# A change to a kernel

A Trainium2 kernel in Tile. Each change is traced through the code before it is run; then its result is given, and at the end why.

## The inputs

From the reference program:

~~~python
kernel_name = 'mk_cond_resid_d4_seqx_r4_9d0153'
~~~

The reference program's inputs, by name, type and shape:

~~~text
x: float32 [32, 64, 1024]
itok_B_78_3631: int32 [32]
itok_B_0_15: int32 [32]
itok_B_1_14: int32 [32]
itok_B_2_6: int32 [32]
L0_cond_log_dt: float32 [64]
L0_cond_C: float32 [64, 64, 2]
L0_cond_log_A_real: float32 [64, 64]
L0_cond_A_imag: float32 [64, 64]
L0_cond_D: float32 [64]
L1_cond_weight: float32 [16, 1024, 1024]
L2_cond_weight: float32 [16, 1024, 1024]
L3_cond_W_gate: float32 [2752, 1024]
L3_cond_W_up: float32 [2752, 1024]
L3_cond_W_down: float32 [1024, 2752]
L3_cond_A_gate: float32 [1, 16, 16, 1024]
L3_cond_B_gate: float32 [1, 16, 2752, 16]
L3_cond_A_up: float32 [1, 16, 16, 1024]
L3_cond_B_up: float32 [1, 16, 2752, 16]
L3_cond_A_down: float32 [1, 16, 16, 2752]
L3_cond_B_down: float32 [1, 16, 1024, 16]
~~~

## The kernel

This version passes the check below. Parts that the changes do not touch are left out, as marked.

~~~python
# ... lines 1 to 4 stand in the diff
from concourse import mybir
from concourse._compat import with_exitstack
F32 = mybir.dt.float32
I32 = mybir.dt.int32
AF = mybir.ActivationFunctionType
# ... lines 10 to 15 stand in the diff
NS = 64
KT = L // P
NCK = 4
BC = B // NCK
TC = BC * H
F = 2752
FM = F // (2 * P)
FH = FM * P
REST = P // 2
BLOCKS = ((0, 2), (2, 6), (6, FM))
MB = 4
MG = 2
NG = FM // MG
EARLY = 16
# ... lines 30 to 36 stand in the diff
QP = KQ * P
# ... lines 38 to 45 stand in the diff
KROW = P + L
TWO_PI = 2.0 * math.pi
MAGIC = 1.5 * 2.0**23
C1 = 6.28125
C2 = float(int((TWO_PI - C1) * 2.0**20) / 2.0**20)
# ... lines 51 to 54 left out
CO_LVAL = 0
# ... lines 56 to 64 left out
def kernel_body(
# ... lines 66 to 73 left out
    ids_lora: bass.AP,
    w1: bass.AP,
    w2: bass.AP,
    wg: bass.AP,
    wu: bass.AP,
    wd: bass.AP,
    ag: bass.AP,
    au: bass.AP,
    ad: bass.AP,
    bgu: bass.AP,
# ... lines 84 to 89 stand in the diff
    nc = tc.nc
    cpool = ctx.enter_context(tc.tile_pool(name="cpool", bufs=1))
    xpool = ctx.enter_context(tc.tile_pool(name="xpool", bufs=2))
    wpool = ctx.enter_context(tc.tile_pool(name="wpool", bufs=ROTATING))
    psum = ctx.enter_context(
        tc.tile_pool(name="psum", bufs=8, space=bass.MemoryType.PSUM)
    )
    dpool = ctx.enter_context(
        tc.tile_pool(name="dpool", bufs=1, space=bass.MemoryType.DRAM)
    )
    def ps_tile(name):
        return psum.tile([P, 512], F32, tag="ps", name=name)
# ... lines 102 to 104 left out
        return xpool.tile([P, KT, TC], F32, tag="x", name=f"x{c}")
    ctx.enter_context(tc.manual_schedule(engines={PE}))
    place = x_tile("_early")
    xs = [x_tile(0)]
# ... lines 109 to 137 left out
        wt = early.pop(0) if own else wpool.tile([P, L], F32, tag="w", name=name)
        w = (w1, w2)[layer]
        load = nc.sync.dma_start(wt, w[bass.ds(e, 1), kt].rearrange("e p f -> p (e f)"))
        return wt, load.ins
    own = {3 * i + 2 for i in range(len(early))}
    held = {}
    def first_weights():
        rotating = [k for k in range(3 * len(early)) if k not in own][:ROTATING]
        last, at_ = [], None
        for k in sorted([*own, *rotating]):
            layer, b = list(layers(0))[k // KT]
            if at_ != k // KT:
                at_, e = k // KT, adapter_id(layer, b, last)
# ... lines 151 to 153 left out
    def weights():
        k = 0
        for layer, b in (at_ for c in range(NCK) for at_ in layers(c)):
            e = None
            for kt in range(KT):
                if k in held:
                    yield held.pop(k)
                else:
                    if e is None:
                        e = adapter_id(layer, b, loads)
                        loads.append(None)
                    wt, loads[-1] = load_weight(e, layer, b, kt, False)
                    yield wt
                k += 1
    stream = weights()
    before = first_weights()
    def fetch(ha):
        for _ in range(FIRST_LOADS if ha == 0 else 1):
            next(before, None)
    convolution(tc, cst, consts, xt, xf, ssm, lens, xs[0], cd, ps_tile, fetch)
# ... lines 174 to 180 stand in the diff
            with tc.issue_after(done_first[0]):
                nc.sync.dma_start(xs[c], xt[:, c])
        n = H // HA // 4
        for q in quarters:
            t = wpool.tile([P, n * HA, KT * BC], F32, tag="w", name=f"cv{c}_{q}")
            with tc.issue_after(done_first[0]):
                nc.sync.dma_start(
                    t.rearrange("p i k -> p (i k)"),
                    cd[c - 1, :, q * n : (q + 1) * n].rearrange("p g e -> p (g e)"),
# ... lines 190 to 200 stand in the diff
    nc.vector.tensor_scalar(
        rowf, il, float(R), cst[:, CO_R : CO_R + 1], ALU.mult, ALU.add
    )
    rows_half = cpool.tile([P, NCK, 2], I32, tag="rowh", name="rows_half")
    nc.vector.tensor_copy(rows_half.rearrange("p c t -> p (c t)"), rowf[:, NCK:])
    rows = cpool.tile([P, NCK, FM + 1], I32, tag="rows", name="rows")
    for c in range(NCK):
        nc.vector.tensor_scalar(
            rows[:, c, :],
            cst[:, CO_OFF : CO_OFF + FM + 1],
            rowf[:, c : c + 1],
# ... lines 212 to 218 stand in the diff
        for kt in range(KT):
            wt = next(stream)
            for s in range(2):
                for i in range(4):
                    nc.tensor.matmul(
                        acc[i * S : (i + 1) * S, s * 256 : (s + 1) * 256],
                        xs[c][:, kt, lo + s * S : lo + (s + 1) * S],
                        wt[:, i * 256 : (i + 1) * 256],
                        start=(kt == 0 and s == 0),
# ... lines 228 to 230 left out
        y = ypool.tile([P, 512], F32, tag="y", name=f"y{layer}_{b}")
        nc.vector.transpose(y, acc)
        cols = xs[c][:, :, lo : lo + H].rearrange("p k (s t) -> p k s t", t=S)
        nc.vector.tensor_add(cols, cols, y.rearrange("p (s k t) -> p k s t", s=2, t=S))
    def adapters(c):
        for layer, b in layers(c):
            yield adapter(layer, b)
    for _ in adapters(0):
# ... lines 239 to 244 stand in the diff
        nc.gpsimd.indirect_dma_start(
            out=t,
            out_offset=None,
            in_=table,
            in_offset=bass.IndirectOffsetOnAxis(ap=at_, axis=0),
        )
    def b_rows(c, piece):
        t = gpool.tile([P, 4, P], F32, tag="bgu", name=f"bgu_{c}_{piece}")
        gather(t.rearrange("p g f -> p (g f)"), bgu, rows[:, c, piece : piece + 1])
        return t
    apool = ctx.enter_context(
        tc.tile_pool(name="apool", bufs=MB // MG, side="right", reuse_waits="tile")
    )
    phase = ExitStack()
    ctx.enter_context(phase)
    qpool = [phase.enter_context(
        tc.tile_pool(name="qpool", bufs=1, side="right", reuse_waits="tile")
    )]
# ... lines 263 to 270 stand in the diff
                    after.enter_context(tc.issue_after(cols[-4]))
                e = nc.values_load(
                    ids_sb[0:1, 2 * B + c * BC + b : 2 * B + c * BC + b + 1],
                    engines=[POOL],
                    min_val=0,
                    max_val=NE - 1,
                )
            load = nc.gpsimd.dma_start(
# ... lines 279 to 287 stand in the diff
        tms[name] = hpool.tile([P, 2 * H], F32, tag=f"tm_{name}", name=f"tm_{name}")
    rest1 = hpool.tile([P, TC], F32, tag="rest1", name="rest1")
    rest2 = hpool.tile([P, 2, TH], F32, tag="rest2", name="rest2")
    def pair(j):
        return slice(2 * R * j, 2 * R * (j + 1))
    def low_rank(at, n, x_of, name):
        ps = ps_tile(f"pl_{name}")[:, : 2 * H]
# ... lines 295 to 305 left out
    def low_rank_down(at, acts, name, tv, last):
        v = gpool.tile([P, 2 * H], F32, tag="tv", name=f"tv_{name}", bufs=2)
        ps = low_rank(at, len(acts), lambda i: acts[i], name)
# ... lines 309 to 316 left out
    def expand(bt, name, groups):
        banks = [ps_tile(f"pe{j}_{name}") for j in range(BC // 2)]
        n = max(at_ for _, at_ in groups) + 1
        for g, (table, at_) in enumerate(groups):
            for j, ps in enumerate(banks):
                nc.tensor.matmul(
                    ps[:, at_ * 2 * H : (at_ + 1) * 2 * H],
                    bt[pair(j), g],
                    tms[table][pair(j)],
                    start=(g == 0),
                    stop=True,
# ... lines 328 to 339 stand in the diff
        nc.vector.tensor_sub(s3, a11, a21)
        nc.vector.tensor_sub(s4, a12, s2)
        return a11, a12, s4, a22, s1, s2, s3
    def stationary(w, n, s):
# ... lines 344 to 351 stand in the diff
        nc.vector.tensor_sub(t3, b22, b12)
        nc.vector.tensor_sub(t4, b21, t2)
# ... lines 354 to 376 stand in the diff
                [wts[m][1] for m in range(MG)],
                [sts[m][:, 0:2] for m in range(MG)],
                [sts[m][:, 2:3] for m in range(MG)],
            ][q]
            n = 1 if q == 3 else 2
            t = qpool[0].tile([P, 2, 4, KQ, P], F32, tag="kept", name=f"kept{q}_{name}", bufs=2)
            a11, a12, a21, a22 = (
                src[m][:, :, k * KQ : (k + 1) * KQ, :] for m in range(MG) for k in range(2)
            )
            sides(a11, a12, a21, a22, *(t[:, :n, i] for i in range(4)))
            nc.gpsimd.dma_start(
                sums[2 * gi + g][2 * q : 2 * q + n].rearrange("j p e -> p j e"),
                t[:, :n].rearrange("p j i k f -> p j (i k f)"),
            )
        def kept_parts():
            d = parts[2 * gi + g]
            for lo, n, at_ in ((0, 1, [wts[m][1][:, 0:1] for m in range(MG)]), (1, 3, sts)):
                to = d[lo : lo + n].rearrange("j p e -> p j e")
                nc.gpsimd.dma_start(
                    to[:, :, : 2 * QP], at_[0][:, :n].rearrange("p j k f -> p j (k f)")
                )
                nc.gpsimd.dma_start(
                    to[:, :, 2 * QP :],
                    at_[1][:, :n, KQ:].rearrange("p j k f -> p j (k f)"),
                )
        for m in range(MG):
            ws = sides_of[m]
            def product(ps, j, start):
                for kt in range(KH):
                    nc.tensor.matmul(
                        ps,
                        ws[j][:, kt, :],
                        xb[j][:, kt, :],
                        start=start and kt == 0,
                        stop=kt == KH - 1,
                        skip_group_check=True,
                    )
            pa, pb, pc = (ps_tile(f"pf{i}_{name}_{m}")[:, :TH] for i in range(3))
# ... lines 415 to 464 stand in the diff
                        nc.tensor.matmul(
                            ps[:, to * TQ : (to + 1) * TQ],
                            w[i][:, k, :],
                            xb[:, j, SLOT[i], k, :],
                            start=start and k == 0 and to == 0,
                            stop=k == KQ - 1,
# ... lines 471 to 496 stand in the diff
            ]
        def quarter(t):
            return [
                t[:, i, :, q * TH : (q + 1) * TH].rearrange("p m (q n) -> p m q n", q=2)
                for i in (0, 1)
                for q in (0, 1)
            ]
# ... lines 504 to 581 stand in the diff
            for t in (0, 1)
        ]
        if c == 0:
            xd = qpool[0].tile([P, 7, KH, TH], F32, tag="xd", name=f"xd_{c}")
            for i, q in enumerate((0, 2, 3)):
                nc.scalar.copy(xd[:, 4 + i], xq[q])
            xb = moving(*xq, *(xd[:, i] for i in range(4)))
            return (xd[:, 4], xd[:, 5], xd[:, 6], *xb[3:])
        xd = qpool[0].tile([P, 7, 7, KQ, TQ], F32, tag="xd", name=f"xd_{c}")
        def q_of(k, t):
            q = xq[2 * k + t].rearrange("p (k s) (t n) -> p k t s n", k=2, t=2)
# ... lines 593 to 640 stand in the diff
                wl = gpool.tile([P, 2, 2, L // 2], F32, tag="lt", name=f"wl_{c}", bufs=1)
                for t in (0, 1):
                    wl_t = wl[:, t].rearrange("p i f -> p (i f)")
# ... lines 644 to 694 stand in the diff
                                *term,
                                start=(s0 == m0 and i == 0 and home[j] % 2 == 0),
# ... lines 697 to 735 stand in the diff
        s1 = ctx.enter_context(tc.tile_pool(name="s1", bufs=1))
        s2 = ctx.enter_context(tc.tile_pool(name="s2", bufs=2))
        s3 = ctx.enter_context(tc.tile_pool(name="s3", bufs=3))
        dram = ctx.enter_context(
            tc.tile_pool(name="kdram", bufs=1, space=bass.MemoryType.DRAM)
        )
        par = s1.tile([P, 6, H], F32, tag="par", name="par")
# ... lines 743 to 749 left out
        def small():
            n_small[0] += 1
            return s1.tile([P, H], F32, tag=f"sm{n_small[0]}", name=f"sm{n_small[0]}")
# ... lines 753 to 950 left out
        ready = [kernels(0), kernels(1)]
# ... lines 952 to 983 left out
def _layouts(np, v):
# ... lines 985 to 991 left out
    ssm = np.stack(
# ... lines 993 to 1000 left out
        axis=1,
    )
    def adapters(w):
        w = w.reshape(NE, KT, 4, S, KT, P)
        return w.transpose(0, 4, 5, 2, 1, 3).reshape(NE, KT, P, L)
    def halves(w, axis):
        w = np.moveaxis(w, axis, 0)
        return w[: 2 * FH].reshape(2, FM, P, -1), w[2 * FH :]
    def hidden(w):
        w, left = halves(w, 0)
        w = w.reshape(2, FM, P, KT, P).transpose(0, 1, 4, 3, 2).reshape(2, FM, P, L)
        left = left.reshape(-1, KT, P).transpose(2, 1, 0)
        return w, left[:, :, :P], left[:, :, P:]
    wg, wg1, wg2 = hidden(v["L3_cond_W_gate"])
    wu, wu1, wu2 = hidden(v["L3_cond_W_up"])
    wr = np.stack([wg1, wu1, np.concatenate([wu2, wg2], axis=2)])
    def quarters(w):
        w = w.reshape(2, NG, MG, P, 2, 2, QP)
        w = np.stack([w[0, :, :, :, 0], w[0, :, :, :, 1], w[1, :, :, :, 1]], axis=1)
# ... lines 1020 to 1029 stand in the diff
    a, left = halves(v["L3_cond_A_down"][0].reshape(NE * R, F), 1)
    a = a.reshape(2, FM, P, NE, R).transpose(3, 2, 0, 1, 4)
    ad = np.zeros((NE, len(BLOCKS), P, 2 * MB, R), np.float32)
    for i, (m0, m1) in enumerate(BLOCKS):
        n = 2 * (m1 - m0)
        ad[:, i, :, :n] = a[:, :, :, m0:m1].reshape(NE, P, n, R)
    left = left.reshape(P + REST, NE, R).transpose(1, 0, 2)
    n = 2 * BLOCKS[0][1]
    ad[:, 0, :, n] = left[:, :P]
    ad[:, 0, REST:, n + 1] = left[:, P:]
    def b_rows(b):
        b, left = halves(b[0].transpose(1, 0, 2).reshape(F, NE * R), 0)
        b = b.reshape(2, NG, MG, P, NE * R).transpose(1, 4, 0, 2, 3)
        return b.reshape(NG, NE * R, 2 * MG, P), left.T
    (bg, bg_left), (bu, bu_left) = b_rows(v["L3_cond_B_gate"]), b_rows(v["L3_cond_B_up"])
    bgu = np.zeros((FM + 1, NE * R, 4, P), np.float32)
# ... lines 1046 to 1052 left out
    half = np.repeat(v["itok_B_2_6"].reshape(2 * NCK, BC // 2), R, axis=1).T
    lora = np.concatenate([lora, np.concatenate([half, half])], axis=1)
    arrays = {
# ... lines 1056 to 1062 left out
        "w1": adapters(v["L1_cond_weight"]),
        "w2": adapters(v["L2_cond_weight"]),
        "wg": wg,
        "wu": wu,
        "wd": wd,
        "ag": ag,
        "au": au,
        "ad": ad,
        "bgu": bgu.reshape((FM + 1) * NE * R, 4 * P),
# ... lines 1072 to 1077 stand in the diff
def kernel(**inputs):
    import numpy as np
    import concourse.bacc as bacc
    from concourse.bass_utils import run_bass_kernel_spmd
    arrays = _layouts(np, {k: np.asarray(a) for k, a in inputs.items()})
# ... lines 1083 to 1098 left out
~~~

## The check

Each version is built for the chip and then run in the instruction-level simulator with its race detector on. The run must end, and the outputs must be finite and agree with the reference within bounds. A version can fail by a data race, a semaphore race, a deadlock, NaN or inf, wrong values, a read of memory that it has not written, or a refusal by the build. The simulator fills memory that was never written with NaN and refuses most reads of bytes that still belong to an earlier tile. Tile gives a tile its slot at its first write; tiles of one tag take their slots in the order in which the code first writes them, while other ready work may be reordered; a deadlock over slots is found when the kernel is built. The race detector takes semaphore waits and drains, with what follows from them, as order. Queue order serves between TensorE's matmuls and transposes, except in the row-tile case below; on another engine it does not order a compute instruction's write after an earlier compute instruction's read, whatever the distance. It also counts as data races, when nothing orders them, two engines on one PSUM bank and 32-partition quadrant, reads included; two matmuls from different row tiles of one tiling mode into one bank and quadrant; and two Pool instructions in which different Q7 cores both read or both write the same 16 partitions, the cores being counted from each operand's start partition. A wait on an engine's compute instruction covers its earlier compute instructions. Most reads of SBUF or PSUM bytes last written under another tensor's name are refused, padding included.

## Change 1, to the kernel above

~~~diff
--- before.py
+++ after.py
@@ -1,4 +1,5 @@
 import math
+from collections import deque
 from contextlib import ExitStack
 import concourse.bass as bass
 import concourse.tile as tile
@@ -10,6 +11,8 @@
 ALU = mybir.AluOpType
 PE = mybir.EngineType.PE
 SP = mybir.EngineType.SP
+DVE = mybir.EngineType.DVE
+ACT = mybir.EngineType.Activation
 POOL = mybir.EngineType.Pool
 P = 128
 B, H, L = 32, 64, 1024
@@ -30,7 +33,7 @@
 FIRST_LOADS = 8
 ROTATING = 9
 HA = 4
-SEG = (2, 4, 2)
+SEG = 2
 TH = TC // 2
 KH = KT // 2
 TQ, KQ = TH // 2, KH // 2
@@ -38,8 +41,6 @@
 R = 16
 S = 32
 NE = 16
-NPIECE = 2 * BC
-AT_GATED, AT_DOWN = 3, 5
 GROUPS = (4, 4, 8, 8, 8, 8, 8, 8, 8)
 HG = max(GROUPS)
 LQ = 32
@@ -84,6 +85,7 @@
     bd: bass.AP,
     wq: bass.AP,
     wr: bass.AP,
+    wd_tile: bass.AP,
     wd_rest: bass.AP,
     out: bass.AP,
 ):
@@ -174,7 +176,15 @@
     for _ in before:
         pass
     came = {}
-    last_add = []
+    later = deque()
+    def fill(us):
+        while later and later[0][0] <= us:
+            cost, f = later.popleft()
+            us -= cost
+            f()
+    def flush():
+        while later:
+            later.popleft()[1]()
     def bring(c, quarters):
         if quarters[0] == 0:
             xs.append(x_tile(c))
@@ -190,11 +200,16 @@
                 )
             came[q] = t
     def take(c, quarters):
-        n = H // 4
+        n, half = H // 4, KT * BC // 2
         for q in quarters:
-            xv = xs[c].rearrange("p k (b h) -> p (k b) h", h=H)[:, :, q * n : (q + 1) * n]
-            with tc.issue_after(last_add[-1]):
-                nc.vector.tensor_add(xv, xv, came.pop(q).rearrange("p i k -> p k i"))
+            t = came.pop(q)
+            for i in (0, 1):
+                def add(q=q, t=t, i=i):
+                    rows_ = slice(i * half, (i + 1) * half)
+                    xv = xs[c].rearrange("p k (b h) -> p (k b) h", h=H)
+                    xv = xv[:, rows_, q * n : (q + 1) * n]
+                    nc.vector.tensor_add(xv, xv, t.rearrange("p i k -> p k i")[:, rows_])
+                later.append((1.0, add))
     il = cpool.tile([P, 3 * NCK], I32, tag="il", name="il")
     nc.sync.dma_start(il, ids_lora)
     rowf = cpool.tile([P, 3 * NCK], F32, tag="rowf", name="rowf")
@@ -212,7 +227,7 @@
             None,
             ALU.add,
         )
-    ypool = ctx.enter_context(tc.tile_pool(name="ypool", bufs=2, reuse_waits="tile"))
+    ypool = ctx.enter_context(tc.tile_pool(name="ypool", bufs=1, reuse_waits="tile"))
     def adapter(layer, b):
         c, lo = b // BC, (b % BC) * H
         acc = ps_tile(f"pa{layer}_{b}")
@@ -239,6 +254,7 @@
         pass
     done_first = [loads[-1]]
     first.close()
+    ctx.enter_context(tc.manual_schedule(engines={DVE, ACT}))
     hpool = ctx.enter_context(tc.tile_pool(name="hpool", bufs=1, reuse_waits="tile"))
     gpool = ctx.enter_context(tc.tile_pool(name="gpool", bufs=2, reuse_waits="tile"))
     def gather(t, table, at_):
@@ -263,8 +279,8 @@
     sums = [dpool.tile([7, P, 4 * QP], F32, tag=f"sums{i}", name=f"sums{i}") for i in range(2 * NG)]
     parts = [dpool.tile([4, P, 3 * QP], F32, tag=f"parts{i}", name=f"parts{i}") for i in range(2 * NG)]
     cols = []
-    def columns(table, c, n, name, tag):
-        raw = gpool.tile([P, BC, n, R], F32, tag=tag, name=f"raw_{name}", bufs=1)
+    def columns(table, c, n, name):
+        raw = gpool.tile([P, BC, n, R], F32, tag="raw", name=f"raw_{name}", bufs=1)
         for b in range(BC):
             with ExitStack() as after:
                 if len(cols) > 3:
@@ -279,9 +295,11 @@
                 raw[:, b], table[bass.ds(e, 1)].rearrange("e p n r -> (e p) n r")
             )
             cols.append(load.ins)
-        t = gpool.tile([P, n, BC, R], F32, tag="at", name=f"at_{name}", bufs=1)
-        nc.scalar.copy(t, raw.rearrange("p b n r -> p n b r"))
-        return t.rearrange("p n b r -> p n (b r)")
+        def in_order():
+            t = gpool.tile([P, n, BC, R], F32, tag="at", name=f"at_{name}", bufs=1)
+            nc.scalar.copy(t, raw.rearrange("p b n r -> p n b r"))
+            return t.rearrange("p n b r -> p n (b r)")
+        return in_order
     FIRST, SECOND = slice(0, P // 2), slice(P // 2, P)
     tms = {}
     for name in "gu":
@@ -328,12 +346,13 @@
                     skip_group_check=True,
                 )
         lt = gpool.tile([P, 4, TC], F32, tag="lt", name=f"lt_{name}", bufs=1)
-        for j, ps in enumerate(banks):
-            nc.scalar.copy(
-                lt[:, :n, 2 * H * j : 2 * H * (j + 1)],
-                ps[:, : n * 2 * H].rearrange("p (i t) -> p i t", i=n),
-            )
-        return lt
+        def take_over():
+            for j, ps in enumerate(banks):
+                nc.scalar.copy(
+                    lt[:, :n, 2 * H * j : 2 * H * (j + 1)],
+                    ps[:, : n * 2 * H].rearrange("p (i t) -> p i t", i=n),
+                )
+        return lt, take_over
     def sides(a11, a12, a21, a22, s1, s2, s3, s4):
         nc.vector.tensor_add(s1, a21, a22)
         nc.vector.tensor_sub(s2, s1, a11)
@@ -344,8 +363,6 @@
         a11, a12, a21, a22 = (w[i][:, k, :n, :] for i in (0, 1) for k in (0, 1))
         s1, s2, s4 = (s[:, i, :n, :] for i in range(3))
         return sides(a11, a12, a21, a22, s1, s2, a21, s4)
-    def s_tile(pool, name):
-        return pool.tile([P, 3, KH, P], F32, tag="s", name=f"s_{name}")
     def moving(b11, b12, b21, b22, t1, t2, t3, t4):
         nc.vector.tensor_sub(t1, b12, b11)
         nc.vector.tensor_sub(t2, b22, t1)
@@ -354,23 +371,23 @@
         return b11, b21, b22, t4, t1, t2, t3
     def low_rank_of(c, gi, g):
         name = f"{c}_{gi}_{g}"
-        lt = expand(b_rows(c, 2 * gi + g), name, [("gu"[g], i) for i in range(4)])
-        return lt.rearrange("p (i m) t -> p i m t", i=2)
-    def halves(c, gi, g, o, xb, between):
+        lt, copy = expand(b_rows(c, 2 * gi + g), name, [("gu"[g], i) for i in range(4)])
+        return lt.rearrange("p (i m) t -> p i m t", i=2), copy
+    def halves_sides(gi, g, m):
+        name = f"{gi}_{g}_{m}"
+        wt = []
+        for i in (0, 1):
+            t = wpool.tile([P, 2, KH, P], F32, tag="w", name=f"wf{i}_{name}")
+            nc.sync.dma_start(
+                t.rearrange("p k s f -> p (k s f)"), (wg, wu)[g][i, MG * gi + m]
+            )
+            wt.append(t)
+        st = qpool[0].tile([P, 3, KH, P], F32, tag=f"s{m}", name=f"s_{name}")
+        return wt, st, stationary(wt, KH, st)
+    def halves(c, gi, g, o, xb, sides0, behind, also=lambda: None):
         name = f"{c}_{gi}_{g}"
-        w = (wg, wu)[g]
-        lt = low_rank_of(c, gi, g)
-        wts, sts, sides_of = [], [], []
-        for m in range(MG):
-            wt = []
-            for i in (0, 1):
-                t = wpool.tile([P, 2, KH, P], F32, tag="w", name=f"wf{i}_{name}_{m}")
-                nc.sync.dma_start(t.rearrange("p k s f -> p (k s f)"), w[i, MG * gi + m])
-                wt.append(t)
-            st = s_tile((gpool, qpool[0])[m], f"{name}_{m}")
-            wts.append(wt)
-            sts.append(st)
-            sides_of.append(stationary(wt, KH, st))
+        lt, copy_lt = low_rank_of(c, gi, g)
+        wts, sts, sides_of = ([x] for x in sides0)
         def kept(q):
             src = [
                 [wts[m][0] for m in range(MG)],
@@ -415,50 +432,66 @@
             c11, c12, c21, c22 = (
                 o[:, i, m, t * TH : (t + 1) * TH] for i in (0, 1) for t in (0, 1)
             )
-            u = gpool.tile([P, TH], F32, tag="u", name=f"u_{name}_{m}")
+            u, v = (
+                gpool.tile([P, 2 * TQ], F32, tag=f"u{i}", name=f"u{i}_{name}_{m}", bufs=1)
+                for i in range(2)
+            )
             product(pa, 0, True)
             nc.scalar.copy(u, pa)
             product(pb, 5, True)
-            nc.scalar.copy(c22, pb)
-            nc.vector.tensor_add(u, c22, u)
+            nc.scalar.copy(v, pb)
+            nc.vector.tensor_add(u, v, u)
+            if m == 0:
+                copy_lt()
+                for at_, x in zip((wts, sts, sides_of), halves_sides(gi, g, 1)):
+                    at_.append(x)
+                kept_parts()
+                also()
+            else:
+                fill(1.3)
             product(pc, 6, True)
             nc.vector.tensor_add(c22, pc, u)
+            if m == 1:
+                fill(1.3)
             product(pb, 4, True)
             nc.vector.tensor_add(c22, pb, c22)
-            if m == 0:
-                kept_parts()
             kept(2 * m)
             product(pa, 1, False)
             nc.scalar.copy(c11, pa)
             product(pb, 2, False)
             nc.vector.tensor_add(c12, pb, u)
+            kept(2 * m + 1)
             product(pc, 3, False)
             nc.vector.tensor_add(c21, pc, u)
-            kept(2 * m + 1)
             o_m = o[:, :, m]
-            done = nc.vector.tensor_add(o_m, o_m, lt[:, :, m])
-            between()
-        last_add.append(done.ins)
-    def quarters(c, gi, g, o, xb, between):
+            nc.vector.tensor_add(o_m, o_m, lt[:, :, m])
+        return behind()
+    def quarters(c, gi, g, o, xb, _, behind, also=lambda: None):
         name = f"{c}_{gi}_{g}"
-        lt = low_rank_of(c, gi, g)
+        lt, copy_lt = low_rank_of(c, gi, g)
         at_sums = {0: 0, 1: 1, 6: 2, 3: 3, 4: 4, 5: 5, 2: 6}
         at_parts = {6: 0, 4: 1, 5: 2, 2: 3}
         raw = {0: 0, 1: 1, 3: 2}
-        def load(j):
-            tb = wpool.tile([P, 3, KQ, P], F32, tag="w", name=f"wb{j}_{name}")
-            src = wq[2 * gi + g, raw[j]] if j in raw else parts[2 * gi + g][at_parts[j]]
-            nc.sync.dma_start(tb.rearrange("p i k f -> p (i k f)"), src)
-            ta = wpool.tile([P, 4, KQ, P], F32, tag="w", name=f"wa{j}_{name}")
-            nc.sync.dma_start(
-                ta.rearrange("p i k f -> p (i k f)"), sums[2 * gi + g][at_sums[j]]
-            )
-            a11, a12, a22 = (tb[:, i] for i in range(3))
-            s1, s2, s3, s4 = (ta[:, i] for i in range(4))
-            return a11, a12, s4, a22, s1, s2, s3
-        def unit(js):
+        def load(js):
+            bs, as_ = [], []
+            for j in js:
+                t = wpool.tile([P, 3, KQ, P], F32, tag="w", name=f"wb{j}_{name}")
+                src = wq[2 * gi + g, raw[j]] if j in raw else parts[2 * gi + g][at_parts[j]]
+                nc.sync.dma_start(t.rearrange("p i k f -> p (i k f)"), src)
+                bs.append(t)
+            for j in js:
+                t = wpool.tile([P, 4, KQ, P], F32, tag="w", name=f"wa{j}_{name}")
+                nc.sync.dma_start(
+                    t.rearrange("p i k f -> p (i k f)"), sums[2 * gi + g][at_sums[j]]
+                )
+                as_.append(t)
+            return [
+                [b[:, 0], b[:, 1], a[:, 3], b[:, 2], a[:, 0], a[:, 1], a[:, 2]]
+                for a, b in zip(as_, bs)
+            ]
+        def unit(js, start, mid, copies=None):
             n = len(js)
-            ws = [load(j) for j in js]
+            ws = load(js)
             def product(ps, i, start):
                 for w, j, to in zip(ws, js, range(n)):
                     for k in range(KQ):
@@ -471,26 +504,38 @@
                             skip_group_check=True,
                         )
             js_ = "".join(map(str, js))
-            banks = [ps_tile(f"pq{i}_{name}_{js_}")[:, : n * TQ] for i in range(5 - n)]
-            pa, pb, pc, pd = (banks + banks[1:2])[:4]
+            banks = [ps_tile(f"pq{i}_{name}_{js_}")[:, : n * TQ] for i in range(4)]
+            pa, pb, pc, pd = banks
             t = gpool.tile([P, 4, 2 * TQ], F32, tag="t", name=f"t_{name}_{js_}", bufs=1)
             c11, c12, c21, c22 = (t[:, i, : n * TQ] for i in range(4))
-            u = gpool.tile([P, 2 * TQ], F32, tag="u", name=f"u_{name}_{js_}")[:, : n * TQ]
+            u, v = (
+                gpool.tile([P, 2 * TQ], F32, tag=f"u{i}", name=f"u{i}_{name}_{js_}", bufs=1)[
+                    :, : n * TQ
+                ]
+                for i in range(2)
+            )
+            fill(start)
             product(pa, 0, True)
             nc.scalar.copy(u, pa)
             product(pb, 5, True)
-            nc.scalar.copy(c22, pb)
-            nc.vector.tensor_add(u, c22, u)
+            nc.scalar.copy(v, pb)
+            if copies:
+                copies()
+            nc.vector.tensor_add(u, v, u)
             product(pc, 6, True)
             nc.vector.tensor_add(c22, pc, u)
             product(pd, 4, True)
             nc.vector.tensor_add(c22, pd, c22)
+            if callable(mid):
+                mid()
+            else:
+                fill(mid)
             product(pa, 1, False)
             nc.scalar.copy(c11, pa)
-            for i in (3, 2) if n == 1 else (2, 3):
-                ps, to = ((pd, c12), (pc, c21))[i - 2]
-                product(ps, i, False)
-                nc.vector.tensor_add(to, ps, u)
+            product(pc, 3, False)
+            nc.vector.tensor_add(c21, pc, u)
+            product(pd, 2, False)
+            nc.vector.tensor_add(c12, pd, u)
             return [
                 t[:, :, i * TQ : (i + 1) * TQ].rearrange("p (m q) n -> p m q n", m=2)
                 for i in range(n)
@@ -504,78 +549,102 @@
         add = nc.vector.tensor_add
         c11, c12, c21, c22 = quarter(o)
         l11, l12, _, _ = quarter(lt)
-        p1, p6 = unit((0, 5))
-        add(c12, p1, p6)
+        (p1,) = unit((0,), 0.9, 0.0, copy_lt)
+        nc.scalar.copy(c12, p1)
+        also()
         add(c11, p1, l11)
-        p2, p7 = unit((1, 6))
+        p6, p7 = unit((5, 6), 1.3, 1.3)
+        add(c12, c12, p6)
         add(c21, c12, p7)
+        def l12_():
+            add(c12, c12, l12)
+            fill(0.6)
+        p5, p4 = unit((4, 3), 0.5, l12_)
+        add(c22, c21, p5)
+        add(c21, c21, p4)
+        add(c12, c12, p5)
+        p2, p3 = unit((1, 2), 0.0, lambda: add(o[:, 1], o[:, 1], lt[:, 1]))
         add(c11, c11, p2)
-        between()
-        p5, p3 = unit((4, 2))
-        add(c22, c21, p5)
-        add(c12, c12, p5)
         add(c12, c12, p3)
-        (p4,) = unit((3,))
-        add(c12, c12, l12)
-        add(c21, c21, p4)
-        done = add(o[:, 1], o[:, 1], lt[:, 1])
-        last_add.append(done.ins)
-        between()
-    def gated(c, gi, xb, between):
+        return behind()
+    def gated(c, gi, xb, sides0, between, behind):
         f = quarters if c else halves
         act = apool.tile([P, 2, MG, TC], F32, tag="act", name=f"act_{c}_{gi}")
-        f(c, gi, 0, act, xb, lambda: between(2 * gi))
-        sg = gpool.tile([P, 2, MG, TC], F32, tag="cu", name=f"sg_{c}_{gi}", bufs=1)
+        sides0 = f(c, gi, 0, act, xb, sides0, lambda: c or halves_sides(gi, 1, 0))
+        between(2 * gi)
+        def silu():
+            for i in (0, 1):
+                nc.scalar.activation(act[:, i], act[:, i], AF.Silu)
+        up = gpool.tile([P, 2, MG, TC], F32, tag="cu", name=f"up_{c}_{gi}", bufs=1)
+        sides0 = f(c, gi, 1, up, xb, sides0, behind, silu)
+        act_d = apool.tile([P, MG, 4, TH], F32, tag="actd", name=f"actd_{c}_{gi}")
+        ab = []
+        def times_up(i):
+            nc.vector.tensor_mul(act[:, i], act[:, i], up[:, i])
+        def moving_act(m):
+            a = act[:, :, m]
+            q = [a[:, h, t * TH : (t + 1) * TH] for h in (0, 1) for t in (0, 1)]
+            ab.append(moving(*q, *(act_d[:, m, j] for j in range(4))))
         for i in (0, 1):
-            nc.scalar.activation(sg[:, i], act[:, i], AF.Sigmoid)
-            nc.vector.tensor_mul(act[:, i], act[:, i], sg[:, i])
-        up = gpool.tile([P, 2, MG, TC], F32, tag="cu", name=f"up_{c}_{gi}", bufs=1)
-        f(c, gi, 1, up, xb, lambda: between(2 * gi + 1))
-        for i in (0, 1):
-            nc.vector.tensor_mul(act[:, i], act[:, i], up[:, i])
-        return act
+            later.append((1.2, lambda i=i: times_up(i)))
+        for m in range(MG):
+            later.append((1.7, lambda m=m: moving_act(m)))
+        return act, ab, sides0
     def rest(c):
         bt = b_rows(c, 2 * NG)
-        for i in range(3):
+        wts, pss = [], []
+        def load():
+            i = len(wts)
             wt = wpool.tile([P, KT, P], F32, tag="w", name=f"wr{i}_{c}")
             nc.sync.dma_start(wt.rearrange("p k f -> p (k f)"), wr[i])
-            if i == 2:
-                lt = expand(bt, f"{c}_rest", (("g", 0), ("u", 1), ("u", 2), ("g", 2)))
-                nc.vector.tensor_add(cs[0], pss[0], lt[:, 0])
-                nc.vector.tensor_add(cs[1], pss[1], lt[:, 1])
-                nc.scalar.activation(rest1, cs[0], AF.Sigmoid)
-                nc.vector.tensor_mul(rest1, rest1, cs[0])
-                nc.vector.tensor_mul(rest1, rest1, cs[1])
-            elif i == 0:
-                pss = []
-                cr = s_tile(gpool, f"cr_{c}")
-                cs = [cr[:, j].rearrange("p k f -> p (k f)") for j in range(3)]
+            wts.append(wt)
+        def products():
+            i = len(pss)
             ps = ps_tile(f"pr{i}_{c}")
             for kt in range(KT):
                 nc.tensor.matmul(
                     ps,
-                    wt[:, kt, :],
+                    wts[i][:, kt, :],
                     xs[c][:, kt, :],
                     start=(kt == 0),
                     stop=(kt == KT - 1),
                 )
             pss.append(ps)
-        v, up = cs[2], cs[0]
-        nc.vector.tensor_add(v, pss[2], lt[:, 2])
+        load()
+        if c == 0:
+            products()
+            nc.scalar.copy(rest1, pss[0])
+            yield
+        load()
+        yield
+        if c:
+            products()
+            nc.scalar.copy(rest1, pss[0])
+        yield
+        products()
+        lt, copy = expand(bt, f"{c}_rest", (("g", 0), ("u", 1), ("u", 2), ("g", 2)))
+        copy()
+        nc.vector.tensor_add(lt[:, 0], lt[:, 0], rest1)
+        nc.vector.tensor_add(lt[:, 1], pss[1], lt[:, 1])
+        nc.scalar.activation(rest1, lt[:, 0], AF.Silu)
+        nc.vector.tensor_mul(rest1, rest1, lt[:, 1])
+        load()
+        products()
+        v, up = lt[:, 2], lt[:, 3]
+        nc.vector.tensor_add(v, pss[2], v)
         nc.scalar.copy(up[SECOND], v[FIRST])
         a = rest2.rearrange("p i t -> p (i t)")
         nc.gpsimd.memset(a[FIRST], 0.0)
-        nc.scalar.activation(a[SECOND], v[SECOND], AF.Sigmoid)
-        nc.vector.tensor_mul(a[SECOND], a[SECOND], v[SECOND])
+        nc.scalar.activation(a[SECOND], v[SECOND], AF.Silu)
         nc.vector.tensor_mul(a[SECOND], a[SECOND], up[SECOND])
+        yield
     SLOT = (0, 2, 3, 6, 4, 5, 1)
-    def prepare(c, name):
+    def prepare(c, name, at):
         x_c = xs[c]
-        at = columns(ag if name == "g" else au, c, KT, f"{name}_{c}", "cu")
         ps = low_rank(at, KT, lambda i: x_c[:, i, :], f"{name}_{c}")
         nc.vector.tensor_mul(tms[name], ps, bmask)
-        if name == "g":
-            return None
+    def moving_of(c):
+        x_c = xs[c]
         xq = [
             x_c[:, k * KH : (k + 1) * KH, t * TH : (t + 1) * TH]
             for k in (0, 1)
@@ -593,48 +662,106 @@
             return [q[:, i] for i in (0, 1)]
         def at_(j):
             return [xd[:, j, 2 * i : 2 * i + 2] for i in (0, 1)]
-        for i in (0, 1):
+        def halves_of(i):
             b11, b12, b21, b22 = (q_of(k, t)[i] for k in (0, 1) for t in (0, 1))
             moving(b11, b12, b21, b22, *(at_(j)[i] for j in (4, 5, 6, 3)))
             for j, q in zip(range(3), (b11, b21, b22)):
                 nc.scalar.copy(at_(j)[i], q)
         b11, b12, b21, b22, t1, t2, t4 = (xd[:, :, i] for i in range(7))
-        moving(b11, b12, b21, b22, t1, t2, b12, t4)
-        return xd
-    def ffn(c, xb, others):
+        return (
+            xd,
+            lambda: halves_of(0),
+            lambda: halves_of(1),
+            lambda: (
+                nc.vector.tensor_sub(t1, b12, b11),
+                nc.vector.tensor_sub(t2, b22, t1),
+                nc.vector.tensor_sub(b12, b22, b12),
+            ),
+            lambda: nc.vector.tensor_sub(t4, b21, t2),
+        )
+    kept_back = []
+    def store():
+        while kept_back:
+            c, h = kept_back.pop()
+            for ht in (h, h + KH):
+                nc.scalar.dma_start(out[c, ht], xs[c][:, ht, :])
+    def ffn(c, xb, sides0, others):
         x_c = xs[c]
-        ready = None
-        due = [0, 0]
-        def other(share, of=4 * (NG - 1) * AT_GATED + (KH + 1) * AT_DOWN):
-            due[0] += share * NPIECE
-            while due[1] * of < due[0]:
+        more_come = c + 1 < NCK
+        def other(us=0.0):
+            if more_come:
+                fill(us)
                 next(others, None)
-                due[1] += 1
-        came_at = [0]
         def between(i):
-            if i >= 2:
-                other(AT_GATED)
-            elif c + 1 < NCK:
-                came_at[0] += 1
-                if came_at[0] == 1:
-                    bring(c + 1, (0, 1))
-                if came_at[0] == 3:
-                    take(c + 1, (0, 1))
-                    bring(c + 1, (2, 3))
-        rest(c)
+            if i > 2:
+                if i == 3:
+                    flush()
+                other(5.0)
+            elif more_come and i < 2:
+                store()
+                bring(c + 1, (2 * i, 2 * i + 1))
+                take(c + 1, (2 * i, 2 * i + 1))
+        left = rest(c)
+        if c == 0:
+            next(left)
         tv = None
         for block, (m0, m1) in enumerate(BLOCKS):
             last = m1 == FM
             n = 2 * (m1 - m0) + (0 if block else 2)
-            acts = []
-            for gi in range(m0 // MG, m1 // MG):
-                acts.append(gated(c, gi, xb, between))
-            at = columns(ad[:, block, :, :n], c, n, f"d{block}_{c}", "t")
+            at = columns(ad[:, block, :, :n], c, n, f"d{block}_{c}")
+            todo = deque((h, s0) for h in range(KH) for s0 in range(m0, m1, SEG))
+            down = {}
+            def down_sides():
+                nonlocal sides0
+                if not todo:
+                    if c == 0 and not last and sides0 is None:
+                        sides0 = halves_sides(m1 // MG, 0, 0)
+                    return
+                h, s0 = todo.popleft()
+                name = f"{c}_{block}_{h}_{s0}"
+                wt = wpool.tile([P, 2, 2, SEG, P], F32, tag="w", name=f"wd_{name}")
+                nc.sync.dma_start(
+                    wt.rearrange("p i k s f -> p (i k s f)"), wd[h, s0 // SEG]
+                )
+                st = gpool.tile([P, 3, SEG, P], F32, tag="s", name=f"s_{name}")
+                down[h, s0] = stationary([wt[:, 0], wt[:, 1]], SEG, st)
+            acts, ab = [], []
+            groups = range(m0 // MG, m1 // MG)
+            for gi in groups:
+                end = gi == groups[-1]
+                def behind():
+                    if end:
+                        down_sides()
+                    elif c == 0:
+                        return halves_sides(gi + 1, 0, 0)
+                act, ab_, sides0 = gated(c, gi, xb, sides0, between, behind)
+                acts.append(act)
+                ab.append(ab_)
+                if end:
+                    flush()
+                    if block:
+                        other()
+                else:
+                    between(2 * gi + 1)
+            if block == 0:
+                next(left)
+                between(1)
+                next(left)
+                flush()
+            for _ in left:
+                pass
+            at = at()
+            down_sides()
+            if block == 0:
+                wl = gpool.tile([P, KH, 3, P], F32, tag="cu", name=f"wm_{c}", bufs=1)
+                nc.sync.dma_start(wl[:, :, :2], wd_tile)
+                nc.vector.tensor_sub(wl[:, :, 2], wl[:, :, 0], wl[:, :, 1])
             if c == 0 and last:
                 phase.close()
                 qpool[0] = ctx.enter_context(
                     tc.tile_pool(name="qpool1", bufs=1, side="right", reuse_waits="tile")
                 )
+            ab = [x for ab_ in ab for x in ab_]
             tiles = [act[:, :, m] for act in acts for m in range(MG)]
             ins = [act[:, i, :] for i in (0, 1) for act in tiles]
             if last:
@@ -644,51 +771,35 @@
                     gather(wl_t[FIRST], bd, rows_half[FIRST, c, t : t + 1])
                     with tc.issue_after(done_first[0]):
                         nc.sync.dma_start(wl_t[SECOND], wd_rest)
-                nc.vector.tensor_sub(wl[:, 1, 0], wl[:, 1, 0], wl[:, 1, 1])
+                if more_come:
+                    table = columns(ag, c + 1, KT, f"g_{c + 1}")
             elif block == 0:
                 ins += [rest1, rest2.rearrange("p i t -> p (i t)")]
-            ab = []
-            for i, act in enumerate(tiles):
-                if i % MG == 0:
-                    t3 = apool.tile([P, MG, 4, TH], F32, tag="actd", name=f"actd_{c}_{m0 + i}")
-                q = [act[:, h, t * TH : (t + 1) * TH] for h in (0, 1) for t in (0, 1)]
-                ab.append(moving(*q, *(t3[:, i % MG, j] for j in range(4))))
             for h in range(KH):
                 name = f"{c}_{block}_{h}"
-                if last and h >= KH - 2 and c + 1 < NCK:
-                    for _ in others:
-                        pass
-                    ready = prepare(c + 1, "gu"[h - KH + 2])
+                if last and h > 1 and more_come:
+                    prepare(c + 1, "gu"[h - 2], ready)
                 banks = [ps_tile(f"po{j}_{name}") for j in range(4)]
                 home = {0: 0, 5: 1, 6: 2, 4: 3, 1: 4, 3: 5, 2: 6}
                 pss = [banks[home[j] // 2][:, home[j] % 2 * TH :][:, :TH] for j in range(7)]
-                for s0 in range(m0, m1, SEG[block]):
-                    nt = min(SEG[block], m1 - s0)
-                    end = s0 + nt == m1
-                    more = int(end and block == 0)
-                    at_ = s0 + (block > 0)
-                    wt = []
-                    for i in (0, 1):
-                        t = wpool.tile([P, 2, KH, P], F32, tag="w", name=f"wd{i}_{name}_{s0}")
-                        nc.sync.dma_start(
-                            t[:, :, : nt + more], wd[i, h, :, :, at_ : at_ + nt + more]
-                        )
-                        wt.append(t)
-                    if more:
-                        w = [t[:, 0, nt] for t in wt]
-                        less = wt[0][:, 1, nt]
-                        nc.vector.tensor_sub(less, *w)
-                        tails = {1: (w[0], 0), 3: (w[1], 0), 4: (w[1], 1), 2: (less, 1)}
+                for s0 in range(m0, m1, SEG):
+                    end = s0 + SEG == m1
+                    ws = down.pop((h, s0))
+                    tails = {}
+                    if block == 0:
+                        w = [wl[:, h, i] for i in range(3)]
+                        tails = {1: (w[0], 0), 3: (w[1], 0), 4: (w[1], 1), 2: (w[2], 1)}
                     elif end and last:
+                        if h == 0:
+                            nc.vector.tensor_sub(wl[:, 1, 0], wl[:, 1, 0], wl[:, 1, 1])
                         w = [[wl[:, t, i, h * P : (h + 1) * P] for i in (0, 1)] for t in (0, 1)]
                         tails = {1: (w[0][0], 0), 3: (w[0][1], 0), 4: (w[1][1], 1), 2: (w[1][0], 1)}
-                    ws = stationary(wt, nt, s_tile(gpool, f"{name}_{s0}"))
                     for j in (0, 5, 6, 4, 1, 3, 2):
-                        terms = [(ws[j][:, i, :], ab[s0 - m0 + i][j]) for i in range(nt)]
-                        if end and (more or last) and j in tails:
+                        terms = [(ws[j][:, i, :], ab[s0 - m0 + i][j]) for i in range(SEG)]
+                        if j in tails:
                             w, t = tails[j]
                             a = rest2[:, t] if last else rest1[:, t * TH : (t + 1) * TH]
-                            terms.insert(nt if s0 == m0 else 0, (w, a))
+                            terms.insert(SEG if s0 == m0 else 0, (w, a))
                         for i, term in enumerate(terms):
                             nc.tensor.matmul(
                                 pss[j],
@@ -697,39 +808,55 @@
                                 stop=(end and i == len(terms) - 1),
                                 skip_group_check=True,
                             )
+                    down_sides()
+                    if s0 == m0 and (block == 1 or (last and h == 0)):
+                        other()
                     if h == 0 and s0 == m0:
                         tv = low_rank_down(at, ins, f"d{block}_{c}", tv, last)
+                    if s0 == m0 and last and h and more_come:
+                        if h < KH - 1:
+                            ready = table()
+                        if h == 1:
+                            table = columns(au, c + 1, KT, f"u_{c + 1}")
+                        steps[h]()
                 u = gpool.tile([P, 3, TH], F32, tag="t", name=f"uo_{name}", bufs=1)
                 p1, p2, p3, p4, p5, p6, p7 = pss
                 x11, x12, x21, x22 = (
                     x_c[:, h + i * KH, t * TH : (t + 1) * TH] for i in (0, 1) for t in (0, 1)
                 )
                 u1, u2, u3 = (u[:, i] for i in range(3))
+                add = nc.vector.tensor_add
                 nc.scalar.copy(u1, p1)
-                nc.vector.tensor_add(u2, p6, u1)
-                nc.vector.tensor_add(u3, p7, u2)
-                nc.vector.tensor_add(x22, p5, x22)
-                nc.vector.tensor_add(x12, p5, x12)
-                nc.vector.tensor_add(x22, x22, u3)
-                nc.vector.tensor_add(x12, x12, u2)
-                nc.vector.tensor_add(x11, p2, x11)
-                nc.vector.tensor_add(x11, x11, u1)
-                nc.vector.tensor_add(x12, p3, x12)
-                nc.vector.tensor_add(x21, p4, x21)
-                nc.vector.tensor_add(x21, x21, u3)
+                store()
+                add(x11, p2, x11)
+                add(u2, p6, u1)
+                add(u3, p7, u2)
+                add(x22, p5, x22)
+                add(x12, p5, x12)
+                add(x21, p4, x21)
+                add(x12, p3, x12)
+                if last and h == KH - 1 and more_come:
+                    steps[KH]()
+                add(x22, x22, u3)
+                add(x12, x12, u2)
+                add(x11, x11, u1)
+                add(x21, x21, u3)
                 if last:
-                    for i in (0, 1):
-                        ht = h + i * KH
-                        nc.scalar.dma_start(out[c, ht], x_c[:, ht, :])
-                if block == 0 and h == 1 and c + 1 < NCK:
-                    take(c + 1, (2, 3))
-                if block == 1 or (last and h < KH - 3):
-                    other(AT_DOWN)
-        return ready
-    prepare(0, "g")
-    xb = prepare(0, "u")
+                    kept_back.append((c, h))
+                if (block == 1 and h < KH - 1) or (last and h == 0):
+                    other()
+                if last and h == 0 and more_come:
+                    steps = moving_of(c + 1)
+        if not more_come:
+            store()
+        return steps[0] if more_come else None
+    for name in "gu":
+        prepare(0, name, columns(ag if name == "g" else au, 0, KT, f"{name}_0")())
+    sides0 = halves_sides(0, 0, 0)
+    xb = moving_of(0)
     for c in range(NCK):
-        xb = ffn(c, xb, adapters(c + 1) if c + 1 < NCK else iter(()))
+        xb = ffn(c, xb, sides0, adapters(c + 1) if c + 1 < NCK else iter(()))
+        sides0 = None
 def convolution(tc, cst, consts, xt, xf, ssm, lens, x0, cd, ps_tile, fetch):
     nc = tc.nc
     with ExitStack() as ctx:
@@ -1020,10 +1147,9 @@
         return np.concatenate([w[:, :, 0, :, 0], w[:, :, 0, :, 1], w[:, :, 1, :, 1]], axis=3)
     wq = np.stack([quarters(wg), quarters(wu)], axis=1).reshape(2 * NG, 3, P, 3 * QP)
     wd, left = halves(v["L3_cond_W_down"], 1)
-    wd = wd.reshape(2, FM, P, 2, KH, P).transpose(3, 4, 2, 0, 1, 5)
-    left1 = np.zeros((2, KH, P, 2, 1, P), np.float32)
-    left1[:, :, :, 0, 0] = left[:P].reshape(P, 2, KH, P).transpose(1, 2, 0, 3)
-    wd = np.concatenate([wd[..., : BLOCKS[0][1], :], left1, wd[..., BLOCKS[0][1] :, :]], axis=4)
+    wd = wd.reshape(2, FM // SEG, SEG, P, 2, KH, P).transpose(5, 1, 3, 4, 0, 2, 6)
+    wd = wd.reshape(KH, FM // SEG, P, 4 * SEG * P)
+    wd_tile = left[:P].reshape(P, 2, KH, P).transpose(0, 2, 1, 3)
     def a_columns(a):
         return a[0].reshape(NE, R, KT, P).transpose(0, 3, 2, 1)
     ag, au = a_columns(v["L3_cond_A_gate"]), a_columns(v["L3_cond_A_up"])
@@ -1072,6 +1198,7 @@
         "bd": bd,
         "wq": wq,
         "wr": wr.reshape(3, P, L),
+        "wd_tile": wd_tile,
         "wd_rest": v["L3_cond_W_down"][:, F - REST :].T,
     }
     return {k: cont(a) for k, a in arrays.items()}
~~~

### Trace

1. Hunks in order.
 - Imports and constants: `deque`, `DVE`, `ACT`; `SEG = 2`; piece counts removed; new argument `wd_tile`.
 - `later`/`fill`/`flush`; `take` queues half adds.
 - `ypool` goes to 1 buffer; DVE and ACT enter `manual_schedule`.
 - `columns` gets tag `raw` and returns a closure for `at`; `expand` returns the bank copies as `take_over`.
 - `halves_sides` uses qpool tags `s0`/`s1`; u/v use tags `u0`/`u1`.
 - `unit` always has four banks, with new groupings.
 - `gated` uses Silu and queues the multiplies; `rest` becomes a generator; `moving_of` returns steps.
 - `ffn` gets `down_sides`, `wm_` on tag `cu`, deferred stores and moved adapters.
 - The `wd` layout is regrouped.

2. Down-weight layout. The host reshapes to (k, g, s, p, i, h, f), and `transpose(5, 1, 3, 4, 0, 2, 6)` gives (h, g, p, i, k, s, f). The load is `wd[h, s0 // SEG]` into order (i k s f) of `[P, 2, 2, SEG, P]`. `stationary([wt[:, 0], wt[:, 1]], ...)` indexes `w[i][:, k, :n, :]`, which agrees. `wd_tile` is (p, h, i, f), and `wl[:, h, i]` reads it with i as output half, as the old left columns did; `wl[:, :, 2]` is w0-w1, the old `less`.

3. Generator `rest`. For c=0 the first `next` does load 0, product 0 and the copy to `rest1`; the second does load 1; the third is a bare yield; the final loop does product 1, expand, load 2, product 2. For c>0: loads 0 and 1; product 0; then the remainder. Indices `len(wts)` and `len(pss)` match. `lt[:, 3]` is not written by `expand` (n=3). Is it read unwritten? `nc.scalar.copy(up[SECOND], v[FIRST])` writes the half that the multiply reads, so it is not.

4. Adapter count must reach 16 before `moving_of(c + 1)`. Block 1: `between(3)`, `between(4)` and the end call give 3; block 2: 6, 7, 8 and the end give 4. Down in block 1: four at `s0 == m0` and three for h<3, so 14. Last block h=0: one inside and one at the end, 16. `steps = moving_of(c + 1)` follows that last call. The x adds are all flushed in block 0, before any adapter.

5. Steps. Index 1 at h=1, 2 at h=2, 3 at h=3, 4 before the final adds; `return steps[0]` is `xd`. Step 3 forms t1, t2 and overwrites b12 by b22-b12 after t1 has read it; step 4 forms t4=b21-t2, as `moving` does. `ready` is set at h=1 (g) and used at h=2 before `table()` for u overwrites `at`; u is used at h=3. The single `at` slot is then free for the next block.

6. Winograd in `unit`. pa: p1, then +p2; pc: p7, then +p4; pd: p5, then +p3; u=p1+p6. c21=pc+u and c12=pd+u, correct. Outer level: `(5, 6)`, `(4, 3)`, `(1, 2)` return p6,p7; p5,p4; p2,p3. c12 gets p1, p6, then l12 after c21 has been formed, then p5, p3. c21=U3+p4 and c22=U3+p5. `o[:, 1] += lt[:, 1]` comes after both. All terms appear once.

7. PSUM slots. `expand` holds four banks until `copies()`, which stands after products 0 and 5; unit 0 needs pa and pb before that, so six live, and eight at most. In `halves` it is 4+2 at `copy_lt()`. `rest` holds pss[1] and four. In down, four `po` banks plus one for `low_rank_down` or an adapter. No bank demand exceeds eight in code order.

8. Fixed DVE order against deferred readers: can an earlier DVE instruction wait for a slot that a queued one frees? `cu`: `up_` is read by `times_up`, queued at 1.2. At c=3 `other` does no fill, so groups 3 to 4 are the hard case. Group 4's gate: `fill(0.9)` runs nothing; unit (5,6) `fill(1.3)` runs times_up 0 and its mid 1.3 runs times_up 1, both before the up tile is written. Group 1 to 2 is closed by `flush()` at i==3; `wm_` follows a flush.

9. `w` slots, nine. c>0, after `between(0)`: cv0 and cv1 live. Unit 0 loads two, and 0.9<1.0 runs no add; unit (5,6) loads four (8 live at most) and its two fills finish cv0. Unit (4,3) loads four with cv1 live and 5,6 finishing: nine. Its fills 0.5 and 0.6 run nothing, but unit (1,2) needs only slots freed by finished units. A strict ring would make the eleventh tile wait on cv1; slots come from a free pool, so unit 0's slots serve.

10. `bgu`, two slots: for c=0 rest's tile stays live over both gate and up. Gate's is released by its `expand`, so up's gather takes it from the pool. The single `s0` slot is rewritten in `behind`, after all uses of the old sides and `kept` sources. The two `s` slots: `down_sides` runs once in `behind`, once before the loop, then after each segment's matmuls, so the oldest is already read.

11. `halves` reads `wts[m]` for both m in `kept(0)`: the m=1 sides are appended inside m==0, before `kept_parts()` and `kept`. `sides0` is None at a block end; `down_sides` with empty `todo` fills it for groups 1 and 3 at c=0. In `quarters` it is ignored.

12. Stores. `kept_back` for h=3 of chunk c-1 is stored in `between(0)` before `bring` writes that x slot; at c=3 the first down `store()` does it, and the final `store()` empties it. The last h's adds precede its store.

13. Operands. Silu is a ScalarE function in place on SBUF; `add(u2, p6, u1)` has one PSUM input. ScalarE reads p1 in p6's bank while VectorE follows; u2 depends on u1.

14. Space in the first phase: xpool 32, wpool 36, apool 32, gpool 41, hpool 5, qpool 56 (xd 28, kept 16, s0 and s1 12), ypool 2: 204 KiB, about 2 KiB above before (raw +4, gpool s -6, qpool s +6, y -2). The Trainium skill puts the usable size near 208 KiB. cpool is partly left out; its printed tiles are some hundreds of bytes, so the exact total cannot be formed.

15. Weighing: no fault was established. Residual risks are the slot order of `w` and `bgu`, which rests on free-pool allocation, and the space left for cpool. The riskiest new access is `times_up` at c=3 against the one `cu` slot, closed by `unit((5, 6), 1.3, 1.3)`. The forecast is a pass, with a deadlock found at build as the likeliest failure.

Verdict before the run: it passes the check (chance of passing: 71 in 100).

### Result

The version passed the check. It also gave the right result on a Trainium2 chip.

## Why change 1 passed

A near version deadlocked:

~~~text
DeadlockException: Deadlock detected!
Tile x2_8079 (needed by I-8080, InstDMACopy from kernel.py::192) is waiting for a slot of tag 'x' of pool 'xpool' (bufs=2); all of that tag's slots are held by x0_73, x1_3454.
Tile raw_d1_1_8611 (needed by I-8622, InstDMACopy from kernel.py::294) is waiting for a slot of tag 'raw' of pool 'gpool' (bufs=1); all of that tag's slots are held by raw_d0_1_7763.
Tile bgu_1_3_8928 (needed by I-8931, InstDMACopy from kernel.py::261) is waiting for a slot of tag 'bgu' of pool 'gpool' (bufs=2); all of that tag's slots are held by bgu_1_10_8336, bgu_1_2_8701.
[cut]
~~~

From that version to this one:

~~~diff
--- before.py
+++ after.py
@@ -699,4 +699,5 @@
                 other(5.0)
             elif more_come and i < 2:
+                store()
                 bring(c + 1, (2 * i, 2 * i + 1))
                 take(c + 1, (2 * i, 2 * i + 1))
~~~

The easiest place to break is the two-slot `x` tag. `ffn` now puts off each pair of output DMAs through `kept_back`, so the last pair of chunk c-1 (h=3) is still pending when chunk c starts. `bring(c + 1, ...)` then makes the first write of a third `x` tile. A slot returns only after every access to its tile, that output DMA included. The `store()` ahead of `bring` in `between` emits the DMA first, so the new load waits only for something already issued.

The near version lacks that one line. Its message shows it: `x2_8079` waits while `x0_73` and `x1_3454` hold both slots. There, `x0`'s last output comes only from the `store()` in the first down pass of chunk 1, after `nc.scalar.copy(u1, p1)`. Likely cycle, as the message is cut: that copy needs down products, these need DVE work placed after `flush()`, whose queued adds need `x2`, which needs `x0`'s slot. DVE and ACT are under `manual_schedule`, so neither passes the blocked work. The `raw` and `bgu` waits are likely consequences. The rule comes from the slot behaviour of Tile and the message. The earlier kernel issued both outputs at once within each `last` pass.

The trace in hindsight. Step 12 decided it: "`kept_back` for h=3 of chunk c-1 is stored in `between(0)` before `bring` writes that x slot". It gave the order without saying that the reverse deadlocks, and step 15 ranked `times_up` as riskiest instead. The recounts agree: 16 adapter calls, eight banks, 204 KiB in the first phase. Steps 9 and 10 rested on allocation from a free pool, and step 14 on left-out `cpool` tiles; the pass settles that these slots and the space suffice in this build, and the correct chip run that the values hold there.

To carry over. When a change postpones the last read of a tile in a tag with few slots, check that the read is issued before the first write of the tile that needs its slot, above all when engines run in fixed order.
